# Diagonal-recurrence layers, selective-scan block and gated feed-forward over 1024 tokens

A Trainium2 kernel in raw Bass, and a series of changes to it. Each change is traced through the code, then its result is given.

After a first part of four recurrent layers, the kernel handles 1024 tokens in four chunks of 256, and one table, `TIMES`, gives every piece of work outside the scan a time; each engine walks rounds of 32 units and runs its share of the pieces in that order. In each unit of rounds 0 to 3 the Vector engine scans one state for half of the channels, the PE turns it into PSUM, and `add_y` adds it into `Y`. Weights stream through `ring`, which has three slots: SP loads item q once item q - 3 has been released, and the PE waits on the load. Most matmul results go alternately through the two MMB banks, in the order of the list `readers`, while the gated feed-forward uses `GUB` and `YAB`. Semaphores, counted per chunk and block, order the engines.

## The inputs

The reference program's inputs, by name, type and shape:

~~~text
L0_attn_x: float32 [2, 512, 512]
L0_attn_Win: float32 [64, 512]
L0_attn_bin: float32 [64]
L0_attn_ln1_w: float32 [4, 64]
L0_attn_ln1_b: float32 [4, 64]
L0_attn_phz_re: float32 [4, 64]
L0_attn_phz_im: float32 [4, 64]
L0_attn_lc_re: float32 [4, 64]
L0_attn_lc_im: float32 [4, 64]
L0_attn_sc_lin: float32 [4, 64]
L0_attn_ln2_w: float32 [4, 64]
L0_attn_ln2_b: float32 [4, 64]
L0_attn_W1: float32 [4, 256, 64]
L0_attn_b1: float32 [4, 256]
L0_attn_W2: float32 [4, 64, 256]
L0_attn_b2: float32 [4, 64]
L0_attn_lnl_w: float32 [64]
L0_attn_lnl_b: float32 [64]
L0_attn_Wout: float32 [512, 64]
L0_attn_bout: float32 [512]
L0_ffn_packed_weight: int32 [512, 256]
L0_ffn_block_scales: float32 [512, 32]
L0_ffn_global_scale: float32 [1]
L0_ffn_lora_A: float32 [16, 512]
L0_ffn_lora_B: float32 [512, 16]
L1_attn_in_proj_w: float32 [512, 2048]
L1_attn_conv_w: float32 [1024, 4]
L1_attn_conv_b: float32 [1024]
L1_attn_x_proj_w: float32 [64, 1024]
L1_attn_dt_proj_w: float32 [1024, 32]
L1_attn_dt_bias: float32 [1024]
L1_attn_A_log: float32 [1024, 16]
L1_attn_D_param: float32 [1024]
L1_attn_out_proj_w: float32 [512, 1024]
L1_attn_dt_ln_w: float32 [32]
L1_attn_B_ln_w: float32 [16]
L1_attn_C_ln_w: float32 [16]
L1_ffn_w1: float32 [1792, 512]
L1_ffn_w1_scale: float32 [14, 4]
L1_ffn_w3: float32 [1792, 512]
L1_ffn_w3_scale: float32 [14, 4]
L1_ffn_w2: float32 [512, 1792]
L1_ffn_w2_scale: float32 [4, 14]
~~~

## The kernel

This version passes the check below. Parts that the changes do not touch are left out, as marked.

~~~python
from contextlib import ExitStack
import concourse.bass as bass
from concourse import mybir
F32 = mybir.dt.float32
I32 = mybir.dt.int32
ALU = mybir.AluOpType
ACT = mybir.ActivationFunctionType
AX_X = mybir.AxisListType.X
P = 128
W = 512
TOK = 1024
SEQ = 512
CH = 256
NCHUNK = TOK // CH
TB = CH // P
KT = W // P
DEPTH, DIM, DFF = 4, 64, 256
DIN, NS, RK = 1024, 16, 32
CT = DIN // P
HCT = CT // 2
INTER = 1792
NJ = INTER // P
SLOTS = 3
UNITS = 2 * NS
DRING = 4
BRING = 3
FINE, COARSE = 32, 16
CST = {}
# ... lines 29 to 32 left out
                  ("b1", 8), ("dt_bias", 8), ("D", 8), ("conv_b", 8), ("conv_w", 32), ("A_log", 128)]:
    CST[_name] = (_at, _at + _n)
    _at += _n
NCST = _at
WP = {}
_at = 0
for _name, _n in [("wout", W), ("xp", CT * 64)]:
    WP[_name] = (_at, _at + _n)
    _at += _n
NWP = _at
NLW = DIN
BEFORE = {
    "attn_out": 1.5, "a_norm": 2, "x1": 3, "xn": 4, "turn_xn": 6.4, "ffn0": 7.5, "ffn1": 8.1,
    "f_stats": 9, "x2": 10, "x2n": 11, "turn_x2": 11.5,
    "in0": 12.5, "in1": 13.5, "in2": 15.6, "in3": 16.5,
    "conv0": 15.5, "conv1": 17, "conv2": 18.5, "conv3": 20.5, "x_proj": 21.5, "ms": 22.2, "norm_bc": 23.2,
    "turn_bc": 24.5, "dt0": 25.5, "log0": 25.6, "dt1": 26.5, "dtx0": 27, "log1": 27.1, "skip0": 27.5, "dtx1": 28.2,
    "skip1": 28.5}
AFTER = {
    "z0": 0.5, "silu0": 1, "gate0": 1.1, "z1": 2.5, "silu1": 3.1, "gate1": 3.2, "z2": 4.5, "silu2": 5, "gate2": 5.1,
    "z3": 5.5, "silu3": 7, "gate3": 7.1, "turn_y0": 7.6, "turn_y1": 8.2,
    "out0": 9.1, "out1": 9.6, "out2": 10.1, "out3": 11.1,
    "o_stats": 12, "x3": 13, "x3n": 14, "turn_x3": 15.1}
FIRST_G, PER_BLOCK = 17, 1
TIMES = {}
for _c in range(NCHUNK):
    for _what, _t in BEFORE.items():
        TIMES[_what, _c] = UNITS * (_c - 1) + _t
    for _what, _t in AFTER.items():
        TIMES[_what, _c] = UNITS * (_c + 1) + _t
    if _c == NCHUNK - 1:
        for _i in range(4):
            TIMES[f"z{_i}", _c] = UNITS * _c + 14.5 + _i
            TIMES[f"silu{_i}", _c] = UNITS * _c + 14.6 + _i
    _per = 1 if _c >= NCHUNK - 2 else PER_BLOCK
    for _i in range(NJ):
        _t = UNITS * (_c + 1) + FIRST_G + _per * _i
        TIMES[f"g{_i}", _c] = _t + 0.7
        TIMES[f"h{_i}", _c] = _t + 1 + 0.3
        TIMES[f"w{_i}", _c] = _t + _per + 0.8
    _t += _per + 0.9 if _c >= NCHUNK - 2 else max(_per + 0.9, UNITS * (_c + 2) + 7.2 - _t)
    TIMES["y_done", _c] = _t
    TIMES["y_stats", _c] = _t + 1
    TIMES["result", _c] = _t + 2
for _what, _t in (("hide", 1.6), ("act", 2.1), ("ffn", 2.5), ("cen1", 3.1), ("var1", 4.1)):
    TIMES["last_" + _what, 0] = -UNITS + _t
ROUNDS = range(-1, NCHUNK + 2)
def pieces(k, u):
    now = UNITS * k + u
    return [key for key, t in sorted(TIMES.items(), key=lambda e: e[1]) if now <= t < now + 1]
ROUND0 = [("cen2", "Y"), ("cen1", "X"), ("var2", "Y"), ("var1", "X"), ("sig1", "X"), ("turn", "X"), ("hide", "Y"),
          ("scan", "X"), ("act", "Y"), ("add", "X"), ("ffn", "Y")]
ORDER0 = []
for _r in range(2 * DEPTH + 2):
    for _what, _who in ROUND0:
        _h = _r % 2 if _who == "X" else 1 - _r % 2
        _l = _r // 2 if _who == "X" else (_r - 1) // 2
        if _who == "X" and (_l < DEPTH or _what in ("cen1", "var1")) or _who == "Y" and 0 <= _l < DEPTH:
            ORDER0.append((_what, _l, _h))
_n = ORDER0.index(("hide", DEPTH - 1, 1))
ORDER0, _last = ORDER0[:_n], ORDER0[_n:]
LAST0 = {"last_" + step[0]: step for step in _last}
PAIRS0 = (0, 2, 1, 3)
UNPACK = 32
UNPACK_AT = ("var1", "var2", "sig1", "hide", "act")
LORA_AT = (("sig1", 3, 1), ("hide", 3, 0), ("scan", 3, 1), ("act", 3, 0))
RSTD_OF = {"a_norm": ("r1", 0), "x1": ("r2", 1), "f_stats": ("r3", 2), "x2": ("r4", 3),
           "o_stats": ("p5", 4), "x3": ("p6", 5), "y_stats": ("p7", 6)}
def parts(what):
    name = what.rstrip("0123456789")
    return name, int(what[len(name):] or 0)
SEGS = [(0, RK), (RK, RK + NS), (RK + NS, RK + 2 * NS)]
def build(nc, a, out):
    ctx = ExitStack()
    with ctx:
        def sb(name, shape, dt=F32):
            return ctx.enter_context(nc.sbuf_tensor(name, shape, dt))
        def sem(name):
            return ctx.enter_context(nc.semaphore(name))
        PS = ctx.enter_context(nc.psum_tensor("PS", [P, 8, 512], F32))
        TR = (0, 1)
        MMB = (2, 3)
        GUB = (4, 5)
        YAB = (6, 7)
# ... lines 117 to 121 left out
        XR = sb("XR", [P, TOK // P, W])
        HT = sb("HT", [P, 2, KT, CH])
        XF = sb("XF", [P, KT, CH])
        LR = sb("LR", [P, TB, W])
        LP = sb("LP", [P, TB, W])
# ... lines 127 to 129 left out
        DT = sb("DT", [P, 2, CT, CH])
        DTX = sb("DTX", [P, 2, CT, CH])
        XI = sb("XI", [P, CT, CH + 4])
        XC = sb("XC", [P, CT, CH])
        TH = sb("TH", [P, 2, CH])
        Y = sb("Y", [P, 2, TB, DIN])
        BB = sb("BB", [P, 2, 2, CH])
        DA = sb("DA", [P, DRING, HCT, CH])
        DBX = sb("DBX", [P, BRING, HCT, CH])
        H = sb("H", [P, 2, HCT, CH])
        HC = sb("HC", [P, UNITS, HCT])
        G = sb("G", [P, 2, W])
        GT = sb("GT", [P, 2, CH])
        HJ = sb("HJ", [P, 2, CH])
        SP = sb("SP", [P, TB, 64])
        SPN = sb("SPN", [P, 2, TB, 64])
        DR = sb("DR", [48, CH])
        HN = sb("HN", [P, SEQ])
        BS = sb("BS", [P, 8, TB, 6])
        MV = sb("MV", [P, 8, TB, 2])
        VE = sb("VE", [P, 8, TB])
        RS = sb("RS", [P, 8, TB])
        MS = sb("MS", [P, 3, TB])
        MSR = sb("MSR", [P, 3, TB])
        half = sb("half", [P, 8])
        NA = sb("NA", [P, P])
# ... lines 156 to 159 left out
        COS = Y[:, 0, :, :].rearrange("p a (b t) -> p (a b) t", t=SEQ)
        SIN = Y[:, 1, :, :].rearrange("p a (b t) -> p (a b) t", t=SEQ)
# ... lines 162 to 167 left out
        UR, VI, HB = (wk2[:, i, :] for i in range(3))
# ... lines 169 to 175 left out
        FR = sb("FR", [P, DEPTH, FINE + 1])
        FI = sb("FI", [P, DEPTH, FINE + 1])
        CR = sb("CR", [P, DEPTH, COARSE + 1])
        CI = sb("CI", [P, DEPTH, COARSE + 1])
# ... lines 180 to 183 left out
        def C(name, i=None):
            lo, hi = CST[name]
            return cst[:, lo:hi] if i is None else cst[:, lo + i:lo + i + 1]
# ... lines 187 to 200 left out
        wsc = nc.dram_tensor("w_scaled", (NJ, P, 1536), F32, kind="Internal").ap()
        b_rows = nc.dram_tensor("b_rows", (NCHUNK, NS, CH), F32, kind="Internal").ap()
        names = """cst_in x_in0 x_in1 x_in2 x_in3 w_in deq_in misc_in
# ... lines 204 to 209 left out
            ld0 ld1 ld2 free0 free1 free2
            attn_out a_read r1_stats r1_rstd xn turned_xn xt
            ffn0_prod ffn0_copied r3_stats r3_rstd x2n turned_x2 ht r2_stats r2_rstd r4_stats r4_rstd
            in_prod in_copied carry tail_kept conv conv_tanh xc
            xp_prod sp ms ms_rstd spn turned_bc dr b_stored
            dt_prod dt_split dt_log dt_ready dtx
            skip_prod skip_copied
            bb0 bb1 dbx decay states state_kept turned_h y_sum
            z_prod z_tanh z_read gated turned_y yt out_prod out_copied
            p5_stats p5_rstd p6_stats p6_rstd x3n turned_x3 xf gu_prod gate_tanh gu_read hj w2_prod y_copied
            p7_stats p7_rstd result stored_out
            dve_step act_step pool_step""".split()
        s = {n: sem(n) for n in names}
        readers = [("xt0_copied", i + 1) for i in range(8)]
        readers += [("weff_ready", i + 1) for i in range(4)]
        for k in ROUNDS:
            for n in range(UNITS):
                for what, c in pieces(k, n):
                    name, i = parts(what)
                    if what == "attn_out":
                        readers += [("a_read", TB * c + tb + 1) for tb in range(TB)]
                    elif name == "z":
                        readers.append(("z_read", 4 * c + i + 1))
                    elif what == "turn_xn":
                        readers += [("xt", TB * c + tb + 1) for tb in range(TB)]
                    elif name == "turn_y":
                        readers += [("yt", 4 * c + 2 * i + h + 1) for h in range(2)]
                    elif name == "ffn":
                        readers.append(("ffn0_copied", TB * c + i + 1))
                    elif name == "out" and i < TB:
                        readers.append(("out_copied", TB * c + i + 1))
                    elif what == "turn_x2":
                        readers += [("ht", TB * c + tb + 1) for tb in range(TB)]
                    elif what == "turn_x3":
                        readers += [("xf", TB * c + tb + 1) for tb in range(TB)]
                    elif name == "in":
                        readers.append(("in_copied", 4 * c + i + 1))
                    elif what == "x_proj":
                        readers.append(("sp", c + 1))
                    elif what == "turn_bc":
                        readers.append(("dr", c + 1))
                    elif what in ("dt0", "dt1"):
                        readers += [("dt_split", 4 * c + 2 * i + m + 1) for m in range(2)]
                    elif name == "skip":
                        readers += [("skip_copied", 4 * c + 2 * i + m + 1) for m in range(2)]
        mm_index = {r: i for i, r in enumerate(readers)}
        def bank(name, value):
            return PS[:, MMB[mm_index[(name, value)] % 2], :]
        stream, last_use = [], {}
        for k in ROUNDS:
            for n in range(UNITS):
                for what, c in pieces(k, n):
# ... lines 262 to 265 left out
                    for it in uses:
                        if it not in last_use:
                            stream.append(it)
                        last_use[it] = (k, n)
        item = {it: q for q, it in enumerate(stream)}
        def loaded(kind, c, i):
            q = item[(kind, c, i)]
            return q % SLOTS, s[f"ld{q % SLOTS}"], 16 * (q // SLOTS + 1)
        def freed(kind, c, i):
            q = item[(kind, c, i)]
            return s[f"free{q % SLOTS}"], q // SLOTS + 1
        def gate_of(c, i):
            return gate_last[:, i, :] if c == NCHUNK - 1 else G[:, i % 2, :]
        def turned_in(g):
            k, u = g // UNITS, g % UNITS
            return GUB if u % 2 and u in (range(UNITS) if k == 0 else range(3, FIRST_G - 1)) else TR
        def turned_before(g):
            return next((f for f in range(g - 1, -1, -1) if turned_in(f) == turned_in(g)), None)
        def in_done(c, m):
            return freed("ip", c, m // 2) if m % 2 else (s["in_prod"], 2 * c + m // 2 + 1)
        def z_done(c, i):
            return freed("ip", c, 2 + i // 2) if i % 2 else (s["z_prod"], 2 * c + i // 2 + 1)
        def out_done(c, tb):
            return freed("op", c, 1) if tb else (s["out_prod"], c + 1)
        NB = [PS[:, h, 0:CH] for h in range(2)]
        VB = [PS[:, h, CH:2 * CH] for h in range(2)]
        HID = [PS[:, 4 + 2 * h:6 + 2 * h, :].rearrange("p b (f t) -> p b f t", f=2) for h in range(2)]
        def half_cols(h):
            return slice(h * CH, (h + 1) * CH)
        block = ctx.enter_context(nc.Block())
        @block.sync
        def _(sp):
# ... lines 298 to 310 left out
            for dst, n in ((lw[:, :], "lw"), (la_at, "la"), (loraB, "lb")):
                sp.dma_start(dst, a[n]).then_inc(s["deq_in"], 16)
            sp.dma_start(scb[:, :], a["sc"][None, :].to_broadcast((P, 12 * NJ))).then_inc(s["misc_in"], 16)
            sp.dma_start(boutb[:, :], a["bout"][None, :].to_broadcast((P, W))).then_inc(s["misc_in"], 16)
            sp.dma_start(rmsb[:, :], a["rms"][None, :].to_broadcast((P, 64))).then_inc(s["misc_in"], 16)
            for j in range(NJ + 1):
                if j < NJ:
                    if j >= SLOTS:
                        sp.wait_ge(s[f"st{j % SLOTS}"], 16 * (j // SLOTS))
# ... lines 320 to 323 left out
            for i in range(SLOTS):
                sp.wait_ge(s[f"st{i}"], 16 * len(range(i, NJ, SLOTS)))
            def fetch(q):
                kind, c, i = stream[q]
                if q >= SLOTS:
                    sp.wait_ge(*freed(*stream[q - SLOTS]))
                dst = ring[:, q % SLOTS, :]
                src = {"ip": a["ip"], "op": a["op"], "w": wsc}[kind][i]
                if kind == "w":
                    dst = dst[:, 0:1536]
                sp.dma_start(dst, src).then_inc(s[f"ld{q % SLOTS}"], 16)
            def spread_b(c, m):
                g = 8 * c + m
                if m == 0:
                    sp.wait_ge(s["b_stored"], 16 * (c + 1))
                if g >= 2:
                    sp.wait_ge(s["dbx"], 4 * (g - 1))
                sp.dma_start(BB[:, g % 2, :, :], b_rows[c, 2 * m:2 * m + 2, :][None, :, :].to_broadcast((P, 2, CH))
                             ).then_inc(s[f"bb{g % 2}"], 16)
# ... lines 343 to 346 left out
            for k in ROUNDS:
                for u in range(UNITS):
# ... lines 349 to 360 left out
                    for what, c in pieces(k, u):
                        if what == "result":
                            sp.wait_ge(s["result"], TB * (c + 1))
                            sp.dma_start(out.rearrange("(n p) v -> p n v", p=P)[:, TB * c:TB * c + TB, :],
                                         XR[:, TB * c:TB * c + TB, :]).then_inc(s["stored_out"], 16)
            while q < len(stream):
                fetch(q)
                q += 1
            sp.wait_ge(s["stored_out"], 16 * NCHUNK)
        @block.tensor
        def _(pe):
            def turn(dst, src, srcs=4):
                for i in range(srcs):
                    last = pe.transpose(dst[:, i * P:(i + 1) * P], src(i), ident)
                return last
            def free(name, value):
                i = mm_index[(name, value)]
                if i >= 2:
                    pe.wait_ge(s[readers[i - 2][0]], readers[i - 2][1])
            pe.wait_ge(s["cst_in"], 16)
            for i in range(TOK // P):
                t = 2 * PAIRS0[i // 2] + i % 2
                pe.wait_ge(s["xn0"], i + 1)
                free("xt0_copied", i + 1)
                turn(bank("xt0_copied", i + 1), lambda e: XN0[:, t, e * P:(e + 1) * P]).then_inc(s["xn0_turned"], 1)
            pe.wait_ge(s["w_in"], 64)
            for h in range(2):
# ... lines 388 to 393 left out
            def first_half(what, l, h):
                at = half_cols(h)
                if what in ("cen1", "cen2"):
                    i = 2 * l + (what == "cen2")
                    pe.wait_ge(s[f"h_new{h}"], i + 1)
                    pe.matmul(NB[h], cen_m, Hs[:, at], start=True, stop=True).then_inc(s[f"centred{h}"], 1)
                elif what in ("var1", "var2"):
                    i = 2 * l + (what == "var2")
                    pe.wait_ge(s[f"squared{h}"], i + 1)
                    pe.matmul(VB[h], avg_m, SQ[:, at], start=True, stop=True).then_inc(s[f"variance{h}"], 1)
                elif what == "hide":
                    pe.wait_ge(s[f"normed{h}"], 2 * l + 2)
                    for f in range(2):
                        for b in range(2):
                            last = pe.matmul(HID[h][:, b, f, :], w1T[64 * b:64 * b + 64, l, f * P:(f + 1) * P],
                                             Z[64 * b:64 * b + 64, at], start=True, stop=True)
                    last.then_inc(s[f"hidden_sum{h}"], 1)
                elif what == "ffn":
                    for b in range(2):
                        for f in range(2):
                            pe.wait_ge(s[f"hidden{h}"], 2 * l + f + 1)
                            last = pe.matmul(VB[h][64 * b:64 * b + 64, :], w2T[:, l, f, :], hid[:, 2 * b + f, at],
                                             start=f == 0, stop=f == 1)
                    last.then_inc(s[f"ffn_sum{h}"], 1)
                if (what, l, h) in LORA_AT:
                    i = LORA_AT.index((what, l, h))
                    pe.wait_ge(s["deq_in"], 16 * 7)
                    free("weff_ready", i + 1)
                    pe.matmul(bank("weff_ready", i + 1), loraA[:, i, :], loraB, start=True, stop=True
                              ).then_inc(s["lora_prod"], 1)
            for step0 in ORDER0:
                first_half(*step0)
            def scan_turn(g):
                pe.wait_ge(s["states"], g + 1)
                before = turned_before(g)
                if turned_in(g) == GUB and g >= 2 * UNITS:
                    pe.wait_ge(s["hj"], NJ * (g // UNITS - 1))
                for tb in range(TB):
                    if before is not None:
                        pe.wait_ge(s["y_sum"], 2 * before + tb + 1)
                    turn(PS[:, turned_in(g)[tb], :], lambda i: H[:, g % 2, i, tb * P:(tb + 1) * P]
                         ).then_inc(s["turned_h"], 1)
            for k in ROUNDS:
                for u in range(UNITS):
                    if 0 <= k < NCHUNK:
                        scan_turn(UNITS * k + u)
                    for what, c in pieces(k, u):
                        name, i = parts(what)
                        b = c // 2
                        if what in LAST0:
                            first_half(*LAST0[what])
                        if what == "attn_out":
                            pe.wait_ge(s[f"hn{c % 2}"], 1)
                            for tb in range(TB):
                                free("a_read", TB * c + tb + 1)
                                t0 = (c % 2) * CH + tb * P
                                pe.matmul(bank("a_read", TB * c + tb + 1), HN[64 * b:64 * b + 64, t0:t0 + P],
                                          woutT[64 * b:64 * b + 64, :], start=True, stop=True
                                          ).then_inc(s["attn_out"], 1)
                        elif what == "turn_xn":
                            for tb in range(TB):
                                pe.wait_ge(s["xn"], TB * c + tb + 1)
                                free("xt", TB * c + tb + 1)
                                turn(bank("xt", TB * c + tb + 1),
                                     lambda e: LR[:, tb, 256 * (e // 2) + e % 2:256 * (e // 2) + 256:2]
                                     ).then_inc(s["turned_xn"], 1)
                        elif name == "ffn":
# ... lines 461 to 468 left out
                        elif what == "turn_x2":
                            for tb in range(TB):
                                pe.wait_ge(s["x2n"], TB * c + tb + 1)
                                free("ht", TB * c + tb + 1)
                                turn(bank("ht", TB * c + tb + 1), lambda e: LR[:, tb, e * P:(e + 1) * P]
# ... lines 474 to 530 left out
                            for kk in range(KT):
                                last = pe.matmul(bank("z_read", 4 * c + i + 1), HT[:, c % 2, kk, tb * P:(tb + 1) * P],
                                                 wi[:, kk, :], start=kk == 0, stop=kk == KT - 1)
                            last.then_inc(z_done(c, i)[0], 1)
                        elif name == "turn_y":
                            for h in range(2):
                                r = 4 * c + 2 * i + h + 1
                                pe.wait_ge(s["gated"], 4 * c + 2 * h + i + 1)
                                free("yt", r)
                                turn(bank("yt", r), lambda e: Y[:, c % 2, i, h * 512 + e * P:h * 512 + (e + 1) * P]
                                     ).then_inc(s["turned_y"], 1)
                        elif name == "out":
                            h, tb = i // 2, i % 2
                            if h == 0:
                                free("out_copied", TB * c + tb + 1)
                            slot, ld, v = loaded("op", c, h)
                            pe.wait_ge(ld, v)
                            pe.wait_ge(s["yt"], 4 * c + 2 * tb + h + 1)
                            wo = ring[:, slot, :].rearrange("p (k n) -> p k n", k=HCT)
                            for e in range(HCT):
                                last = pe.matmul(bank("out_copied", TB * c + tb + 1),
                                                 XC[:, HCT * h + e, tb * P:(tb + 1) * P], wo[:, e, :],
                                                 start=h == 0 and e == 0, stop=h == 1 and e == HCT - 1)
                            if tb == 1:
                                last.then_inc(freed("op", c, h)[0], 1)
                            elif h == 1:
                                last.then_inc(s["out_prod"], 1)
                        elif what == "turn_x3":
                            for tb in range(TB):
                                pe.wait_ge(s["x3n"], TB * c + tb + 1)
                                free("xf", TB * c + tb + 1)
                                turn(bank("xf", TB * c + tb + 1), lambda e: LP[:, tb, e * P:(e + 1) * P]
                                     ).then_inc(s["turned_x3"], 1)
                        elif name == "g":
                            slot, ld, v = loaded("w", c, i)
                            pe.wait_ge(ld, v)
                            pe.wait_ge(s["xf"], TB * (c + 1))
                            g = NJ * c + i
                            if g >= 2:
                                pe.wait_ge(s["hj"], g - 1)
                            if i < 2 and c < NCHUNK - 1:
                                pe.wait_ge(s["y_sum"], 2 * (UNITS * (c + 1) + FIRST_G - 1))
                            for e in range(2):
                                for kk in range(KT):
                                    last = pe.matmul(PS[:, GUB[g % 2], e * CH:(e + 1) * CH],
                                                     ring[:, slot, (e * KT + kk) * P:(e * KT + kk + 1) * P],
                                                     XF[:, kk, :], start=kk == 0, stop=kk == KT - 1)
                            last.then_inc(s["gu_prod"], 1)
                        elif name == "w":
                            slot, _, _ = loaded("w", c, i)
                            g = NJ * c + i
                            pe.wait_ge(s["hj"], g + 1)
                            if i == 0 and c >= 1:
                                pe.wait_ge(s["y_copied"], TB * c)
                            for tb in range(TB):
                                last = pe.matmul(PS[:, YAB[tb], :], HJ[:, g % 2, tb * P:(tb + 1) * P],
                                                 ring[:, slot, 1024:1536], start=i == 0, stop=i == NJ - 1)
                            last.then_inc(freed("w", c, i)[0], 1)
        @block.scalar
        def _(act):
            step = [0]
            def link(ins):
                step[0] += 1
                ins.then_inc(s["act_step"], 1)
                act.wait_ge(s["act_step"], step[0])
# ... lines 596 to 612 left out
            def first_half(what, l, h):
                at = half_cols(h)
                if what in ("cen1", "cen2"):
                    act.wait_ge(s[f"centred{h}"], 2 * l + (what == "cen2") + 1)
                    act.activation(SQ[:, at], NB[h], ACT.Square).then_inc(s[f"squared{h}"], 1)
                elif what in ("var1", "var2"):
                    act.wait_ge(s[f"variance{h}"], 2 * l + (what == "var2") + 1)
                    link(act.activation(RSTD[:, at], VB[h], ACT.Ln, bias=C("eps")))
                    act.activation(RSTD[:, at], RSTD[:, at], ACT.Exp, scale=-0.5).then_inc(s[f"rstd{h}"], 1)
                elif what == "sig1":
                    act.wait_ge(s[f"normed{h}"], 2 * l + 1)
                    act.activation(T0[:, at], Z[:, at], ACT.Exp, scale=-1.0).then_inc(s[f"exped{h}"], 1)
                    act.wait_ge(s[f"clamped{h}"], 3 * l + 1)
                    link(act.activation(T0[:, at], T0[:, at], ACT.Ln, bias=1.0))
                    act.activation(T0[:, at], T0[:, at], ACT.Exp, scale=-1.0).then_inc(s[f"sigmoid{h}"], 1)
                elif what == "hide":
                    act.wait_ge(s[f"hidden_sum{h}"], l + 1)
                    for f in range(2):
                        act.activation(hth[:, f::2, at], HID[h][:, :, f, :], ACT.Exp, scale=-1.0,
                                       bias=b1n[:, 2 * l + f:2 * l + f + 1]).then_inc(s[f"exped{h}"], 1)
                elif what == "act":
                    for f in range(2):
                        act.wait_ge(s[f"clamped{h}"], 3 * l + 2 + f)
                        link(act.activation(hth[:, f::2, at], hth[:, f::2, at], ACT.Ln, bias=1.0))
                        act.activation(hth[:, f::2, at], hth[:, f::2, at], ACT.Exp, scale=-1.0
                                       ).then_inc(s[f"sigmoid{h}"], 1)
# ... lines 639 to 655 left out
            for k in ROUNDS:
                for u in range(UNITS):
# ... lines 658 to 663 left out
                    for what, c in pieces(k, u):
# ... lines 665 to 738 left out
                        elif name == "z":
# ... lines 740 to 743 left out
                            elif i < 2 and c >= 1:
                                act.wait_ge(s["gated"], r - 2)
                                if c >= 2:
                                    act.wait_ge(s["result"], TB * (c - 1))
                            elif r > 2:
                                act.wait_ge(s["gated"], r - 2)
# ... lines 750 to 762 left out
                        elif name == "out" and i >= TB:
# ... lines 764 to 769 left out
                            act.activation(LP[:, tb, :], bank("out_copied", TB * c + tb + 1), ACT.Copy
                                           ).then_inc(s["out_copied"], 1)
                        elif what == "turn_x3":
                            for tb in range(TB):
                                act.wait_ge(s["turned_x3"], TB * c + tb + 1)
                                if c and tb == 0:
                                    act.wait_ge(s["gu_prod"], NJ * c)
                                act.activation(XF[:, :, tb * P:(tb + 1) * P],
                                               bank("xf", TB * c + tb + 1).rearrange("p (k t) -> p k t", k=KT),
                                               ACT.Copy).then_inc(s["xf"], 1)
                        elif name == "g":
                            g = NJ * c + i
                            act.wait_ge(s["gu_prod"], g + 1)
                            if g >= 2:
                                act.wait_ge(s["hj"], g - 1)
                            act.activation(GT[:, g % 2, :], PS[:, GUB[g % 2], 0:CH], ACT.Tanh, scale=0.5
                                           ).then_inc(s["gate_tanh"], 1)
                        elif what == "y_done":
                            act.wait_ge(*freed("w", c, NJ - 1))
                            act.wait_ge(s["gated"], 4 * min(c + 2, NCHUNK - 1))
                            if c == NCHUNK - 1:
                                act.wait_ge(s["result"], TB * c)
                            for tb in range(TB):
                                act.activation(G[:, tb, :], PS[:, YAB[tb], :], ACT.Copy).then_inc(s["y_copied"], 1)
        @block.gpsimd
        def _(pool):
            step = [0]
            def link(ins):
                step[0] += 1
                ins.then_inc(s["pool_step"], 1)
                pool.wait_ge(s["pool_step"], step[0])
# ... lines 801 to 804 left out
            def rstd(st, v, dst, src, n, done):
                pool.wait_ge(s[st], v)
                pool.tensor_tensor(dst, src, half[:, 0:n], ALU.pow).then_inc(s[done], 1)
# ... lines 808 to 847 left out
            def keep(g):
                pool.wait_ge(s["states"], g + 1)
                pool.tensor_copy(HC[:, g % UNITS, :], H[:, g % 2, :, CH - 1]).then_inc(s["state_kept"], 1)
# ... lines 851 to 875 left out
        def _(dve):
            step = [0]
            def mark(ins):
                step[0] += 1
                ins.then_inc(s["dve_step"], 1)
            def settle():
                dve.wait_ge(s["dve_step"], step[0])
            def link(ins):
                mark(ins)
                settle()
            def tt(o, x, y, op):
                return dve.tensor_tensor(o, x, y, op)
            def ts(o, x, s1, s2, op0, op1=None):
                return dve.tensor_scalar(o, x, s1, s2, op0) if op1 is None else dve.tensor_scalar(o, x, s1, s2, op0, op1)
            def stt(o, x, sc, y, op0, op1):
                return dve.scalar_tensor_tensor(o, x, sc, y, op0, op1)
            def stats(src, i, eps, done):
                for tb in range(TB):
                    mark(dve.bn_stats(BS[:, i, tb, :], src(tb)))
                settle()
                for tb in range(TB):
                    mark(dve.bn_aggr(MV[:, i, tb, :], BS[:, i, tb, :]))
                settle()
                ts(VE[:, i, :], MV[:, i, :, 1], eps, None, ALU.add).then_inc(s[done], 1)
            def normalise(dst, src, i, tb):
                return ts(dst, src, MV[:, i, tb, 0:1], RS[:, i, tb:tb + 1], ALU.subtract, ALU.mult)
# ... lines 902 to 906 left out
            link(tt(pz[:, 4, :], pz[:, 2, :], pz[:, 3, :], ALU.add))
            ts(pz[:, 0, :], pz[:, 4, :], 1e-19, None, ALU.max).then_inc(s["unit"], 1)
            mark(ts(pz[:, 5, :], pz[:, 4, :], 1e-19, None, ALU.is_gt))
            mark(ts(pz[:, 6, :], pz[:, 4, :], 1e-19, None, ALU.is_le))
# ... lines 911 to 949 left out
            def powers(R, I, top):
                m = 1
                while m < top:
                    bc = (P, DEPTH, m)
                    cmul((R[:, :, m + 1:2 * m + 1], I[:, :, m + 1:2 * m + 1]),
                         (R[:, :, 1:m + 1], I[:, :, 1:m + 1]),
                         (R[:, :, m:m + 1].to_broadcast(bc), I[:, :, m:m + 1].to_broadcast(bc)), (DEPTH, m))
                    m *= 2
# ... lines 958 to 1001 left out
            def first_half(what, l, h):
# ... lines 1003 to 1034 left out
                elif what == "add":
                    settle()
                    link(tt(MR[:, at], MR[:, at], MI[:, at], ALU.add))
                    stt(Hs[:, at], MR[:, at], C("scl", l), Hs[:, at], ALU.mult, ALU.add).then_inc(s[f"h_new{h}"], 1)
                    dve.wait_ge(s[f"h_new{h}"], 2 * l + 2)
                    mark(ts(HB[:, at], Hs[:, at], C("b2", l), None, ALU.add))
# ... lines 1041 to 1049 left out
                elif what == "ffn":
                    dve.wait_ge(s[f"ffn_sum{h}"], l + 1)
                    settle()
                    tt(Hs[:, at], VB[h], HB[:, at], ALU.add).then_inc(s[f"h_new{h}"], 1)
                if what in UNPACK_AT and unpacked[0] < UNPACK:
                    unpack(unpacked[0])
                    unpacked[0] += 1
# ... lines 1057 to 1064 left out
            def scan(g):
                k, u = g // UNITS, g % UNITS
                dve.wait_ge(s["decay"], g + 1)
                dve.wait_ge(s["dbx"], g + 1)
                if g >= 2:
                    dve.wait_ge(s["turned_h"], 2 * (g - 1))
                    dve.wait_ge(s["state_kept"], g - 1)
                for i in range(HCT):
                    first = HC[:, u, i:i + 1] if k % 2 else 0.0
                    last = dve.tensor_tensor_scan(H[:, g % 2, i, :], DA[:, g % DRING, i, :], DBX[:, g % BRING, i, :],
                                                  first, ALU.mult, ALU.add)
                last.then_inc(s["states"], 1)
            def add_y(g):
                k, u = g // UNITS, g % UNITS
                n, h = u // 2, u % 2
                if u == 0:
                    dve.wait_ge(s["skip_copied"], 4 * (k + 1))
                for tb in range(TB):
                    dve.wait_ge(s["turned_h"], 2 * g + tb + 1)
                    if u >= 2:
                        dve.wait_ge(s["y_sum"], 2 * (g - 2) + tb + 1)
                    y = Y[:, k % 2, tb, 512 * h:512 * h + 512]
                    cn = SPN[:, k % 2, tb, 48 + n:49 + n]
                    stt(y, PS[:, turned_in(g)[tb], :], cn, y, ALU.mult, ALU.add).then_inc(s["y_sum"], 1)
            def norm_and_add(src, i, c, stat):
                for tb in range(TB):
                    mark(normalise(src[:, tb, :], src[:, tb, :], i, tb))
                settle()
                for tb in range(TB):
                    x = XR[:, TB * c + tb, :]
                    mark(tt(x, x, src[:, tb, :], ALU.add))
                settle()
                stats(lambda tb: XR[:, TB * c + tb, :], i + 1, 1e-5, stat)
            for k in ROUNDS:
                for u in range(UNITS):
                    if 0 <= k < NCHUNK:
                        scan(UNITS * k + u)
                        if u:
# ... lines 1103 to 1105 left out
                    for what, c in pieces(k, u):
                        name, i = parts(what)
                        if what in LAST0:
                            first_half(*LAST0[what])
                        elif what == "a_norm":
                            dve.wait_ge(s["misc_in"], 48)
                            if c:
                                dve.wait_ge(s["turned_x2"], TB * c)
                            for tb in range(TB):
                                dve.wait_ge(s["attn_out"], TB * c + tb + 1)
                                tt(LR[:, tb, :], bank("a_read", TB * c + tb + 1), boutb[:, :], ALU.add
                                   ).then_inc(s["a_read"], 1)
                            dve.wait_ge(s["a_read"], TB * (c + 1))
                            stats(lambda tb: LR[:, tb, :], 0, 1e-5, "r1_stats")
                        elif what == "x1":
                            dve.wait_ge(s["r1_rstd"], c + 1)
                            norm_and_add(LR, 0, c, "r2_stats")
                        elif what == "xn":
                            dve.wait_ge(s["r2_rstd"], c + 1)
                            for tb in range(TB):
                                normalise(LR[:, tb, :], XR[:, TB * c + tb, :], 1, tb).then_inc(s["xn"], 1)
                        elif what == "f_stats":
                            dve.wait_ge(s["ffn0_copied"], TB * (c + 1))
# ... lines 1129 to 1132 left out
                        elif what == "x2n":
                            dve.wait_ge(s["r4_rstd"], c + 1)
                            for tb in range(TB):
                                normalise(LR[:, tb, :], XR[:, TB * c + tb, :], 3, tb).then_inc(s["x2n"], 1)
                        elif name == "conv":
                            if i == 0 and c >= 2:
# ... lines 1139 to 1188 left out
                        elif name == "gate":
                            h, tb = i // 2, i % 2
                            dve.wait_ge(s["z_read"], 4 * c + i + 1)
                            if i == 0:
                                dve.wait_ge(s["y_sum"], 2 * UNITS * (c + 1))
                            y = Y[:, c % 2, tb, 512 * h:512 * h + 512]
                            stt(y, gate_of(c, i), 0.5, y, ALU.mult, ALU.mult).then_inc(s["gated"], 1)
                        elif what == "o_stats":
                            dve.wait_ge(s["out_copied"], TB * (c + 1))
                            stats(lambda tb: LP[:, tb, :], 4, 1e-5, "p5_stats")
                        elif what == "x3":
# ... lines 1200 to 1205 left out
                        elif name == "h":
# ... lines 1207 to 1210 left out
                            if g >= 2:
                                dve.wait_ge(*freed("w", (g - 2) // NJ, (g - 2) % NJ))
                            stt(HJ[:, g % 2, :], GT[:, g % 2, :], 0.5, PS[:, GUB[g % 2], CH:2 * CH],
                                ALU.mult, ALU.mult).then_inc(s["hj"], 1)
                        elif what == "y_stats":
                            dve.wait_ge(s["y_copied"], TB * (c + 1))
                            stats(lambda tb: G[:, tb, :], 6, 1e-5, "p7_stats")
                        elif what == "result":
# ... lines 1219 to 1222 left out
                            for tb in range(TB):
                                x = XR[:, TB * c + tb, :]
                                tt(x, x, G[:, tb, :], ALU.add).then_inc(s["result"], 1)
def kernel(**inputs):
    import numpy as np
# ... lines 1228 to 1231 left out
    def twice(m):
        m = m.reshape(-1, DIM).T
        return np.concatenate([m, m])
    def tiles(m):
        return m.reshape(CT, P, -1).transpose(1, 0, 2).reshape(P, -1)
# ... lines 1237 to 1271 left out
    aps = {n: nc.dram_tensor(f"in_{n}", x.shape, mybir.dt.from_np(x.dtype), kind="ExternalInput").ap()
           for n, x in arrays.items()}
    out = nc.dram_tensor("out_0", (TOK, W), F32, kind="ExternalOutput").ap()
# ... lines 1275 to 1278 left out
~~~

## The check

Each version is built for the chip and then run in the instruction-level simulator with its race detector on. The run must end, and the outputs must be finite and agree with the reference within bounds. A version can fail by a data race (a PSUM bank conflict among them), a semaphore race, a deadlock, NaN or inf, wrong values, a read of memory that it has not written, or a refusal by the build. The simulator fills memory that was never written with NaN and refuses most reads of bytes that still belong to an earlier tile.

## Change 1, to the kernel above

~~~diff
--- before.py
+++ after.py
@@ -53,7 +53,7 @@
     "z3": 5.5, "silu3": 7, "gate3": 7.1, "turn_y0": 7.6, "turn_y1": 8.2,
     "out0": 9.1, "out1": 9.6, "out2": 10.1, "out3": 11.1,
     "o_stats": 12, "x3": 13, "x3n": 14, "turn_x3": 15.1}
-FIRST_G, PER_BLOCK = 17, 1
+FIRST_G, PER_BLOCK = 17, 2
 TIMES = {}
 for _c in range(NCHUNK):
     for _what, _t in BEFORE.items():
@@ -70,10 +70,9 @@
         TIMES[f"g{_i}", _c] = _t + 0.7
         TIMES[f"h{_i}", _c] = _t + 1 + 0.3
         TIMES[f"w{_i}", _c] = _t + _per + 0.8
-    _t += _per + 0.9 if _c >= NCHUNK - 2 else max(_per + 0.9, UNITS * (_c + 2) + 7.2 - _t)
-    TIMES["y_done", _c] = _t
-    TIMES["y_stats", _c] = _t + 1
-    TIMES["result", _c] = _t + 2
+    TIMES["y_done", _c] = _t + _per + 0.9
+    TIMES["y_stats", _c] = _t + _per + 1
+    TIMES["result", _c] = _t + _per + 2
 for _what, _t in (("hide", 1.6), ("act", 2.1), ("ffn", 2.5), ("cen1", 3.1), ("var1", 4.1)):
     TIMES["last_" + _what, 0] = -UNITS + _t
 ROUNDS = range(-1, NCHUNK + 2)
@@ -236,8 +235,8 @@
                         readers += [("yt", 4 * c + 2 * i + h + 1) for h in range(2)]
                     elif name == "ffn":
                         readers.append(("ffn0_copied", TB * c + i + 1))
-                    elif name == "out" and i < TB:
-                        readers.append(("out_copied", TB * c + i + 1))
+                    elif name == "out" and i % 2 == 0:
+                        readers.append(("out_copied", TB * c + i // 2 + 1))
                     elif what == "turn_x2":
                         readers += [("ht", TB * c + tb + 1) for tb in range(TB)]
                     elif what == "turn_x3":
@@ -276,11 +275,6 @@
             return s[f"free{q % SLOTS}"], q // SLOTS + 1
         def gate_of(c, i):
             return gate_last[:, i, :] if c == NCHUNK - 1 else G[:, i % 2, :]
-        def turned_in(g):
-            k, u = g // UNITS, g % UNITS
-            return GUB if u % 2 and u in (range(UNITS) if k == 0 else range(3, FIRST_G - 1)) else TR
-        def turned_before(g):
-            return next((f for f in range(g - 1, -1, -1) if turned_in(f) == turned_in(g)), None)
         def in_done(c, m):
             return freed("ip", c, m // 2) if m % 2 else (s["in_prod"], 2 * c + m // 2 + 1)
         def z_done(c, i):
@@ -425,13 +419,10 @@
                 first_half(*step0)
             def scan_turn(g):
                 pe.wait_ge(s["states"], g + 1)
-                before = turned_before(g)
-                if turned_in(g) == GUB and g >= 2 * UNITS:
-                    pe.wait_ge(s["hj"], NJ * (g // UNITS - 1))
                 for tb in range(TB):
-                    if before is not None:
-                        pe.wait_ge(s["y_sum"], 2 * before + tb + 1)
-                    turn(PS[:, turned_in(g)[tb], :], lambda i: H[:, g % 2, i, tb * P:(tb + 1) * P]
+                    if g >= 1:
+                        pe.wait_ge(s["y_sum"], 2 * (g - 1) + tb + 1)
+                    turn(PS[:, TR[tb], :], lambda i: H[:, g % 2, i, tb * P:(tb + 1) * P]
                          ).then_inc(s["turned_h"], 1)
             for k in ROUNDS:
                 for u in range(UNITS):
@@ -568,8 +559,6 @@
                             g = NJ * c + i
                             if g >= 2:
                                 pe.wait_ge(s["hj"], g - 1)
-                            if i < 2 and c < NCHUNK - 1:
-                                pe.wait_ge(s["y_sum"], 2 * (UNITS * (c + 1) + FIRST_G - 1))
                             for e in range(2):
                                 for kk in range(KT):
                                     last = pe.matmul(PS[:, GUB[g % 2], e * CH:(e + 1) * CH],
@@ -1085,7 +1074,7 @@
                         dve.wait_ge(s["y_sum"], 2 * (g - 2) + tb + 1)
                     y = Y[:, k % 2, tb, 512 * h:512 * h + 512]
                     cn = SPN[:, k % 2, tb, 48 + n:49 + n]
-                    stt(y, PS[:, turned_in(g)[tb], :], cn, y, ALU.mult, ALU.add).then_inc(s["y_sum"], 1)
+                    stt(y, PS[:, TR[tb], :], cn, y, ALU.mult, ALU.add).then_inc(s["y_sum"], 1)
             def norm_and_add(src, i, c, stat):
                 for tb in range(TB):
                     mark(normalise(src[:, tb, :], src[:, tb, :], i, tb))
~~~

The change spreads the `g`, `h` and `w` pieces of chunks 0 and 1 over two units each, retimes `y_done`, `y_stats` and `result`, turns every state through `TR`, and registers `out_copied` readers at `out0` and `out2`. Two things are to be checked: whether each `ring` slot is freed before the PE waits on its next load, and whether the `readers` order matches the order in which MMB banks are taken.

`SLOTS` is 3, so the PE must issue the release of item q - 3 before it waits on item q. Chunk 0 now has `g{i}` at 49.7 + 2i and `w{i}` at 51.8 + 2i, mixed in round 2 with chunk 1. First uses there, up to `g13`, run ip 2 (64.5), w 8 (65.7), w 9 (67.7), ip 3 (68.5), w 10 (69.7), w 11 (71.7), op 0 (73.1), w 12 (73.7), op 1 (74.1), w 13 (75.7). The items three back are released at 61.8, 63.8, 65.8, 66.5, 67.8, 69.8, 69.5, 71.8, 73.8 and 73.6. Every release comes first; the tightest is `w11` before `out2`. Chunk 1 repeats this 32 units later, and later chunks keep one unit per block.

The PE takes the `out` banks at `out0` and `out1`, where `h == 0`. `readers` lists them at `out0` and `out2`. Between 9.6 and 10.1 stand only `g12`, `w11` and `x2`, none of them a reader, so both orders agree. With all states in `TR`, `scan_turn` waits for `add_y(g - 1)` on the same bank.

Verdict: it passes the check.

Result: the version passed the check.

## Change 2, to the kernel above

~~~diff
--- before.py
+++ after.py
@@ -540,7 +540,7 @@
                                 turn(bank("yt", r), lambda e: Y[:, c % 2, i, h * 512 + e * P:h * 512 + (e + 1) * P]
                                      ).then_inc(s["turned_y"], 1)
                         elif name == "out":
-                            h, tb = i // 2, i % 2
+                            tb, h = i // 2, i % 2
                             if h == 0:
                                 free("out_copied", TB * c + tb + 1)
                             slot, ld, v = loaded("op", c, h)
@@ -568,8 +568,6 @@
                             g = NJ * c + i
                             if g >= 2:
                                 pe.wait_ge(s["hj"], g - 1)
-                            if i < 2 and c < NCHUNK - 1:
-                                pe.wait_ge(s["y_sum"], 2 * (UNITS * (c + 1) + FIRST_G - 1))
                             for e in range(2):
                                 for kk in range(KT):
                                     last = pe.matmul(PS[:, GUB[g % 2], e * CH:(e + 1) * CH],
~~~

The change makes the `out` matmuls finish one token block before the next, and drops the `y_sum` wait ahead of the first two `g` pieces. Two things are to be checked: whether `add_y` has finished reading the `GUB` banks before `g` matmuls write them, and whether each `op` slot is loaded when the new order needs it and released only after its last use.

For rounds 1 and up `turned_in` gives `GUB` only to odd units 3 to 15; `g0` and `g1` run in units 17 and 18. With e = 32(c + 1), the dropped wait asked for `y_sum` at 2(e + 16). In unit 17 the PE first runs `scan_turn(e + 17)`, a `TR` state whose predecessor there is e + 16, so it waits for 2(e + 16) + 1 and + 2. The Trainium skill (PSUM — Partial Sum Buffer) calls VectorE's queue strict FIFO, with increments on completion. `add_y(e + 15)`, the last `GUB` reader, is therefore done before `g0`.

`out0` and `out1` now run block 0 on op 0 and op 1, `out2` and `out3` block 1. With `w13` at 31.8, no other ring piece lies between 9.1 and 11.1, so op 0 and op 1 are neighbours in `stream`. Three before op 1 stands ip 2, released by `z1` at 2.5, or for chunk 3 w 12 of chunk 2, a round earlier. Both precede `out1` at 9.6. Releases under `tb == 1` fall at `out2` and `out3`, each slot's last use. No reader lies between `out1`, where `readers` lists block 1, and `out2`, where the PE now takes its bank, so the MMB order holds.

Verdict: it passes the check.

Result: the version passed the check.

## Change 3, on top of change 1

~~~diff
--- before.py
+++ after.py
@@ -42,9 +42,9 @@
 NWP = _at
 NLW = DIN
 BEFORE = {
-    "attn_out": 1.5, "a_norm": 2, "x1": 3, "xn": 4, "turn_xn": 6.4, "ffn0": 7.5, "ffn1": 8.1,
-    "f_stats": 9, "x2": 10, "x2n": 11, "turn_x2": 11.5,
-    "in0": 12.5, "in1": 13.5, "in2": 15.6, "in3": 16.5,
+    "attn_out": 1.5, "a_norm": 2, "x1": 3, "xn": 4, "turn_xn": 6.4, "ffn0": 7.5, "ffn1": 8,
+    "f_stats": 9, "x2": 10, "x2n": 11, "turn_x2": 12,
+    "in0": 13.5, "in1": 14.5, "in2": 15.6, "in3": 17.5,
     "conv0": 15.5, "conv1": 17, "conv2": 18.5, "conv3": 20.5, "x_proj": 21.5, "ms": 22.2, "norm_bc": 23.2,
     "turn_bc": 24.5, "dt0": 25.5, "log0": 25.6, "dt1": 26.5, "dtx0": 27, "log1": 27.1, "skip0": 27.5, "dtx1": 28.2,
     "skip1": 28.5}
@@ -235,8 +235,8 @@
                         readers += [("yt", 4 * c + 2 * i + h + 1) for h in range(2)]
                     elif name == "ffn":
                         readers.append(("ffn0_copied", TB * c + i + 1))
-                    elif name == "out" and i % 2 == 0:
-                        readers.append(("out_copied", TB * c + i // 2 + 1))
+                    elif name == "out" and i < TB:
+                        readers.append(("out_copied", TB * c + i + 1))
                     elif what == "turn_x2":
                         readers += [("ht", TB * c + tb + 1) for tb in range(TB)]
                     elif what == "turn_x3":
~~~

The change moves `ffn1`, `turn_x2`, `in0`, `in1` and `in3` to other times within the round and registers the `out_copied` readers at `out0` and `out1`. Two things are to be checked: whether each `conv` piece still follows the `in` pieces whose `XI` columns it reads, and whether `readers` lists the `out_copied` entries in the order in which the PE takes the MMB banks.

`conv0` to `conv3` stay at 15.5, 17, 18.5 and 20.5, while `in0` to `in3` now stand at 13.5, 14.5, 15.6 and 17.5. An MMB bank holds 512 floats, two tiles of 256 columns, so four `in` pieces fill the eight tiles of `XI`, and four `conv` pieces take them. One table orders every engine, and each `in{i}` precedes `conv{i}` by 2 to 3 units. `turn_x2` at 12 still lies between `x2n` at 11 and `in0`. The ring order is kept too: `in3` precedes `g0` at 17.7, and in round 2 `in0` at 77.5 follows `w12` at 75.8, whose slot it takes.

With `h, tb = i // 2, i % 2`, the PE calls `free("out_copied", TB * c + tb + 1)` at `out0` for block 0 and at `out1` for block 1. The condition `i < TB` appends `TB * c + 1` and `TB * c + 2` at those same pieces. Each other entry from the loop is appended at its own piece, so moved pieces move in both orders. `turn_x2` waits for both copies after `out3` at 11.1 has been issued.

Verdict: it passes the check.

Result: the version passed the check.

## Change 4, on top of change 1

~~~diff
--- before.py
+++ after.py
@@ -235,8 +235,8 @@
                         readers += [("yt", 4 * c + 2 * i + h + 1) for h in range(2)]
                     elif name == "ffn":
                         readers.append(("ffn0_copied", TB * c + i + 1))
-                    elif name == "out" and i % 2 == 0:
-                        readers.append(("out_copied", TB * c + i // 2 + 1))
+                    elif name == "out" and i < TB:
+                        readers.append(("out_copied", TB * c + i + 1))
                     elif what == "turn_x2":
                         readers += [("ht", TB * c + tb + 1) for tb in range(TB)]
                     elif what == "turn_x3":
@@ -531,7 +531,7 @@
                                 turn(bank("yt", r), lambda e: Y[:, c % 2, i, h * 512 + e * P:h * 512 + (e + 1) * P]
                                      ).then_inc(s["turned_y"], 1)
                         elif name == "out":
-                            h, tb = i // 2, i % 2
+                            tb, h = i // 2, i % 2
                             if h == 0:
                                 free("out_copied", TB * c + tb + 1)
                             slot, ld, v = loaded("op", c, h)
~~~

The change runs both halves of one token block's `out` matmuls before the other block's, and registers the `out_copied` readers at `out0` and `out1`. Two things are to be checked: whether the `ring` slot for `("op", c, 1)` can be freed and loaded before `out1` waits on it, and whether `bank("out_copied", ...)` is free when each block's first matmul writes it.

In round 2 chunk 0 has `g11` at 71.7, `g12` at 73.7 and `w11` at 73.8; chunk 1 has `out0` to `out2` at 73.1, 73.6 and 74.1. The PE queue is thus `out0`, `out1`, `g12`, `w11`, `out2`. Under `tb, h = i // 2, i % 2`, `out1` reads op 1. The lines filling `stream` are unedited, and the starting `h` first reads op 1 at `out2`, so the order is w 11, op 0, w 12, op 1.

With three slots, op 1 takes the slot of w 11. SP's `fetch` waits for that release, which only the last matmul of `w11` gives. The PE meets `pe.wait_ge(ld, v)` in `out1` before it, so PE waits for SP and SP for PE. Listing order cannot open the circle: op 0 is released at `out2`, so w 11, op 0, op 1 and w 12 would all have to be resident by `g12`.

The banks are no obstacle: the two `out_copied` entries are adjacent in `readers`, and their `free` calls wait on the `yt` copies of `turn_y1`.

Verdict: it deadlocks.

Result: the version deadlocked.

~~~text
DeadlockException: Deadlock detected!
simulate(): machine quiescent with 14 timeline(s) still parked — deadlock:
  Core 0: PE waits for SP, SP waits for PE.
  Core 0: PE is stuck at I-2194 (EventSemaphore, just before kernel.py:542): ld2 (Sem159) is 128 and must be >= 144. SP I-226 (DMACopy, kernel.py:328) would add 16, but SP is stuck at it; 17 more instructions would add to it.
  Core 0: SP is stuck at I-226 (DMACopy, kernel.py:328): free2 (Sem162) is 7 and must be >= 8. PE I-2212 (Matmult, kernel.py:575) would add 1, but comes 15 instructions after I-2194, where PE is stuck
~~~
